# A change to a kernel

A Trainium2 kernel in raw Bass. Each change is traced through the code before it is run; then its result is given, and at the end why.

## The inputs

From the reference program:

~~~python
kernel_name = 'mk_recurrent_d2_jaxref_r8_923da4'
~~~

The reference program's inputs, by name, type and shape:

~~~text
L0_attn_x: float32 [16, 256, 128]
L0_attn_conv_w: float32 [128, 1, 4]
L0_attn_conv_b: float32 [128]
L0_attn_W_r: float32 [128, 128]
L0_attn_b_r: float32 [128]
L0_attn_W_i: float32 [128, 128]
L0_attn_b_i: float32 [128]
L0_attn_log_a: float32 [128]
L0_attn_W_out: float32 [128, 128]
L0_attn_gamma: float32 [128]
L0_ffn_ln1_g: float32 [128]
L0_ffn_ln1_b: float32 [128]
L0_ffn_w_qkv: float32 [128, 384]
L0_ffn_b_qkv: float32 [384]
L0_ffn_w_o: float32 [128, 128]
L0_ffn_b_o: float32 [128]
L0_ffn_ln2_g: float32 [128]
L0_ffn_ln2_b: float32 [128]
L0_ffn_gate_w: float32 [128, 8]
L0_ffn_gate_b: float32 [8]
L0_ffn_W1: float32 [8, 128, 512]
L0_ffn_b1: float32 [8, 512]
L0_ffn_W2: float32 [8, 512, 128]
L0_ffn_b2: float32 [8, 128]
L1_attn_qkv_w: float32 [384, 128]
L1_attn_q_norm_w: float32 [8]
L1_attn_q_norm_b: float32 [8]
L1_attn_k_norm_w: float32 [8]
L1_attn_k_norm_b: float32 [8]
L1_attn_proj_w: float32 [128, 128]
L1_attn_proj_b: float32 [128]
L1_ffn_w_gate: float32 [352, 128]
L1_ffn_w_up: float32 [352, 128]
L1_ffn_w_down: float32 [128, 352]
~~~

## The kernel

This version passes the check below. Parts that the changes do not touch are left out, as marked.

~~~python
from contextlib import ExitStack
import numpy as np
import concourse.bass as bass
from concourse import mybir
F32 = mybir.dt.float32
BF16 = mybir.dt.bfloat16
I32 = mybir.dt.int32
ALU = mybir.AluOpType
ACT = mybir.ActivationFunctionType
AX = mybir.AxisListType
P = 128
D = 128
# ... lines 13 to 16 left out
NT = 4
GROUP = NT * TILE
SEQS = GROUP // L
E = 8
# ... lines 21 to 42 left out
ROW = D + E
# ... lines 44 to 51 left out
MORE_COLS = (("before", P), ("centre_d", P), ("wo_t", P), ("iota", P), ("slot", NSLOT), ("row0", NSLOT), ("order", E),
             ("blocks", 32), ("code", 2), ("expert", 1), ("pick", 3))
MORE = {n: sum(w for _, w in MORE_COLS[:i]) for i, (n, _) in enumerate(MORE_COLS)}
NMORE = sum(w for _, w in MORE_COLS)
VECS = ["conv_w0", "conv_w1", "conv_w2", "conv_w3", "conv_b", "b_r", "b_i", "log_a", "ln1_g", "ln1_b",
        "b_q", "b_k", "ln2_g", "ln2_b", "qn_w", "qn_b", "kn_w", "kn_b", "b_o", "b_v"]
# ... lines 58 to 61 left out
ROWS_BC = ["b_o", "gamma", "proj_b"]
ROWI = {n: i for i, n in enumerate(ROWS_BC)}
class Steps:
    def __init__(self, eng, sem, start=0):
        self.eng, self.sem, self.base, self.n = eng, sem, start, 0
    def turn(self, base):
        self.base, self.n = base, 0
    def mark(self, ins):
        self.n += 1
        ins.then_inc(self.sem, 1)
    def sync(self):
        self.eng.wait_ge(self.sem, self.base + self.n)
    def link(self, ins):
        self.mark(ins)
        self.sync()
def tiles(g, n=NT):
    return bass.ds(g * NT, n)
def bc_last(t, n, w):
    return t[:, 0:n].unsqueeze(2).broadcast_to([P, n, w])
class Shared:
# ... lines 82 to 89 left out
    def sb(self, ctx, name, shape, dt=F32):
        return ctx.enter_context(self.nc.sbuf_tensor(self.name(name), shape, dt))
    def ps(self, ctx, name, shape, dt=F32):
        return ctx.enter_context(self.nc.psum_tensor(self.name(name), shape, dt))
    def v(self, name):
        i = VEC[name]
        return self.vec[:, i:i + 1]
    def m(self, name):
        return self.mat[:, MAT[name], :]
    def rowbc(self, name, n):
        return self.row[:, ROWI[name], :].unsqueeze(1).broadcast_to([P, n, D])
def build(nc, x, vecs, b1v, mats, w1, w2, b2, gate_w, rows, gate_b, w4, consts, more, out):
    with ExitStack() as top:
        S = Shared(nc)
        T = x.shape[0]
        S.NG, S.NSEQ, S.NTILE, S.out = T // GROUP, T // L, T // TILE, out
        S.q_scr = [nc.dram_tensor(f"q_scratch{l}", [SLOTS, DK, H, T], BF16).ap() for l in range(2)]
        S.k_scr = [nc.dram_tensor(f"k_scratch{l}", [SLOTS, DK, H, T], BF16).ap() for l in range(2)]
        S.hn_scr = nc.dram_tensor("hn_scratch", [T, D], F32).ap()
        S.w1_dram, S.w2_dram, S.w4_dram = w1, w2, w4
        S.y_scr = nc.dram_tensor("y_scratch", [2 * T, D], F32).ap()
        S.x_all = S.sb(top, "x_all", [P, S.NTILE, D])
        S.y_all = S.sb(top, "y_all", [P, S.NTILE, D])
        S.s_all = S.sb(top, "s_all", [P, S.NTILE, D])
        S.v_all = S.sb(top, "v_all", [P, S.NTILE, H, VW])
        S.ks = [S.sb(top, f"ks{u}", [P, H // 2, L], BF16) for u in range(2)]
        S.qs = [S.sb(top, f"qs{u}", [P, H // 2, L], BF16) for u in range(2)]
        S.neg_max = S.sb(top, "neg_max", [P, 2, 2, H // 2])
        S.max_rest = S.sb(top, "max_rest", [P, 2, 2, H // 4])
        S.max_parts = [S.sb(top, f"max_parts{i}", [P, 2, 2, 3, H // 4], BF16) for i in range(2)]
        S.max_rows = [S.sb(top, f"max_rows{i}", [3 * H // 2, L], BF16) for i in range(2)]
        S.exp_table = S.sb(top, "exp_table", [P, 1])
        S.vec = S.sb(top, "vec", [P, NVEC])
        S.mat = S.sb(top, "mat", [P, len(MATS), D])
        S.row = S.sb(top, "row", [P, len(ROWS_BC), D])
        S.gb_row = S.sb(top, "gb_row", [P, E])
        cst = S.sb(top, "cst", [P, 2, P])
        S.ident, S.center = (cst[:, i, :] for i in range(2))
        S.ident_b = S.sb(top, "ident_b", [P, P], BF16)
        S.m_half = S.sb(top, "m_half", [P, 8])
        S.eps_c = S.sb(top, "eps_c", [P, 1])
        S.quarter = S.sb(top, "quarter", [P, 1])
        S.one = S.sb(top, "one", [P, 1])
        S.cut = S.sb(top, "cut", [P, 1])
        S.hb_r = S.sb(top, "hb_r", [P, 1])
        S.hb_i = S.sb(top, "hb_i", [P, 1])
        S.c4 = S.sb(top, "c4", [P, 1])
        S.wgu_t = S.sb(top, "wgu_t", [P, 2, I2])
        S.wd_t = S.sb(top, "wd_t", [P, 3, D])
        S.stats_ready = S.sem("stats_ready")
        S.both_in = [S.sem("both_in0"), S.sem("both_in1")]
        S.operands_in = [[[S.sem(f"operands_in{layer}{u}{half}") for half in range(2)] for u in range(2)] for layer in range(2)]
        S.rows_in = [[S.sem(f"rows_in{layer}{half}") for half in range(2)] for layer in range(2)]
        S.first_full, S.first_free, S.first_split, S.first_steps = (
            [S.sem(f"{n}{layer}") for layer in range(2)] for n in ("first_full", "first_free", "first_split", "first_steps"))
        S.cst_in, S.w_in, S.mat_in, S.w4_in, S.moe_in = (
            S.sem(n) for n in ("cst_in", "w_in", "mat_in", "w4_in", "moe_in"))
        S.x_in = [S.sem(f"x_in{g}") for g in range(S.NG)]
        with ExitStack() as layer0:
            S.rows = S.sb(layer0, "rows", [P, S.NTILE, ROW])
            S.gw_sb = S.sb(layer0, "gw_sb", [P, E])
            S.gcol = S.sb(layer0, "gcol", [P, E])
            S.gshift = S.sb(layer0, "gshift", [P, E])
# ... lines 153 to 156 left out
            S.more = S.sb(layer0, "more", [P, NMORE])
            S.wo_g, S.xbias_g = S.sb(layer0, "wo_g", [P, ROW]), S.sb(layer0, "xbias_g", [P, E])
# ... lines 159 to 163 left out
            with nc.cleanup_on_exit():
                phase_pre0(S, x, vecs, b1v, mats, b2, gate_w, rows, gate_b, cst, consts, more)
# ... lines 166 to 188 left out
def fp4_round(eng, st, w, m, meanwhile=lambda: None):
    st.mark(eng.tensor_tensor(w, w, m, ALU.add))
# ... lines 191 to 195 left out
def fp4_scale(dve, st, nblk, amax, inv):
    st.link(dve.tensor_scalar(amax[:, 0:nblk], amax[:, 0:nblk], 1.0 / 6.0, 1e-12, ALU.mult, ALU.max))
    st.mark(dve.reciprocal(inv[:, 0:nblk], amax[:, 0:nblk]))
# ... lines 199 to 223 left out
def store_all_parts(sp, S, layer, parts, ready, stored):
    def store(g, u):
        cols = slice(g * GROUP, (g + 1) * GROUP)
        for part in range(3):
            sp.wait_ge(ready[part], g + 1)
            n, at = 3 - part, SLOT_OF[part]
            sp.dma_start(S.k_scr[layer][at:at + n, :, :, cols].rearrange("s d h t -> (d h) s t"),
                         parts[u][:, 1, part, :].unsqueeze(1).broadcast_to([P, n, GROUP])).then_inc(stored[u], 16)
# ... lines 232 to 243 left out
def load_operands(sp, S, layer, b, u, half):
    quarter = H // 4
    cols = bass.ds(b * L, L)
    for scr, dst in ((S.k_scr[layer], S.ks[u]), (S.q_scr[layer], S.qs[u])):
# ... lines 248 to 252 left out
def maximum_product(pe, S, bk, u, h, qt):
    rows = slice(side(h) * SIDE, side(h) * SIDE + PARTS_K)
    return pe.matmul(bk[:, qt * L:(qt + 1) * L], S.qs[u][rows, place(h), qt * P:(qt + 1) * P],
                     S.ks[u][rows, place(h), :], start=True, stop=True)
# ... lines 257 to 259 left out
        last = pe.transpose(turned[:, qt * P:(qt + 1) * P],
                            S.max_parts[half][:, qt].rearrange("p g k h -> p (g k h)"), S.ident_b[:])
    return last
def take_maximum(dve, S, bk, h):
    col = side(h) * (H // 4) + place(h) % (H // 4)
    return dve.tensor_reduce(S.neg_max[:, h // (H // 2), :, col:col + 1],
                             bk[:].rearrange("p (q t) -> p q t", t=L), AX.X, ALU.max, negate=True)
def split_maxima(pool, st, S, half):
    parts = S.max_parts[half]
    maxima = S.neg_max[:, half].rearrange("p q (g i) -> p q g i", g=2)
    ones = S.one[:].unsqueeze(2).unsqueeze(3).broadcast_to([P, 2, 2, H // 4])
    st.link(pool.tensor_tensor(parts[:, :, :, 0, :], maxima, ones, ALU.mult))
    pool.tensor_tensor(S.max_rest[:], maxima, parts[:, :, :, 0, :], ALU.subtract)
    st.link(pool.tensor_tensor(parts[:, :, :, 1, :], maxima, parts[:, :, :, 0, :], ALU.subtract))
    return pool.tensor_tensor(parts[:, :, :, 2, :], S.max_rest[:], parts[:, :, :, 1, :], ALU.subtract)
def queries_with_maxima(sp, S, layer, u, half):
    quarter = H // 4
    for g in range(2):
        at = g * SIDE + PARTS_K
        sp.dma_start(S.qs[u][at:at + 3, half * quarter:(half + 1) * quarter, :],
                     S.max_rows[half][g * 3 * quarter:(g + 1) * 3 * quarter, :]).then_inc(S.rows_in[layer][half], 16)
def first_products(pe, S, layer, banks, uses):
    for i in uses:
        bk, h = banks[i % 2], FIRST[i]
        if i >= 2:
            pe.wait_ge(S.first_free[layer], i - 1)
        if h is None:
            pe.wait_ge(S.first_split[layer], 1)
            last = turn_maxima(pe, S, bk, 0)
        else:
            if h % (H // 2) == 2:
                pe.wait_ge(S.operands_in[layer][0][h // (H // 2)], 64)
            for qt in range(2):
                last = maximum_product(pe, S, bk, 0, h, qt)
        last.then_inc(S.first_full[layer], 1)
def first_maxima(dve, S, layer, banks, uses):
    for i in uses:
        bk, h = banks[i % 2], FIRST[i]
        dve.wait_ge(S.first_full[layer], i + 1)
        if h is None:
            taken = dve.tensor_copy(S.max_rows[0][:], bk[0:3 * H // 2, 0:L // 2].bitcast(BF16))
        else:
            taken = take_maximum(dve, S, bk, h)
        taken.then_inc(S.first_free[layer], 1)
def first_split(pool, S, layer):
    pool.wait_ge(S.first_free[layer], 8)
    split_maxima(pool, Steps(pool, S.first_steps[layer]), S, 0).then_inc(S.first_split[layer], 1)
def first_queries(sp, S, layer):
    sp.wait_ge(S.first_free[layer], 13)
    queries_with_maxima(sp, S, layer, 0, 0)
def parts_free(eng, stored, g, u):
    eng.wait_ge(stored[u], (g - u) * (16 * STORES // 2) + 16)
def phase_pre0(S, x, vecs, b1v, mats, b2, gate_w, rows, gate_b, cst, consts, more):
    nc = S.nc
    NG = S.NG
    with ExitStack() as ctx:
        sb = lambda n, shape, dt=F32: S.sb(ctx, n, shape, dt)
        sem = S.sem
        two = lambda n, shape, dt=F32: [sb(f"{n}{u}", shape, dt) for u in range(2)]
        N_FIRST, N_MORE = 3, 7
        lna, gw = sb("lna", [P, 4]), sb("gw", [P, E])
        b2_in, b2_rest = sb("b2_in", [3 * E, D]), sb("b2_rest", [3 * E, D])
        b2_part = [sb(f"b2_part{i}", [3 * E, D], BF16) for i in range(3)]
        stats = sb("stats", [P, NT, 6])
        mv, ve, vr = two("mv", [P, NT, 2]), two("ve", [P, NT]), two("vr", [P, NT])
        rstd_x, rstd_h = two("rstd_x", [P, NT]), two("rstd_h", [P, NT])
        xn, hn, h1_t = two("xn", [P, NT, D]), sb("hn", [P, NT, D]), two("h1_t", [P, GROUP])
        parts, rest = two("parts", [P, 2, 3, GROUP], BF16), two("rest", [P, 2, GROUP])
        p_xn, p_hn, p_v, p_g = (S.ps(ctx, n, [P, 512]) for n in ("p_xn", "p_hn", "p_v", "p_g"))
        p_q, p_k = ([S.ps(ctx, f"{n}{u}", [P, 512]) for u in range(2)] for n in ("p_q", "p_k"))
        steps_dve, steps_pool = sem("steps_dve"), sem("steps_pool")
        names = ("var_ready", "rstd_x_ready", "rstd_h_ready", "xn_ready", "xn_turned", "xnt_ready", "xn_kept", "hn_ready",
                 "hn_turned", "ht_ready", "gates_in", "gates_kept", "qkv_done", "part1_ready", "rest_ready",
                 "part2_ready", "parts_ready", "v_kept")
        (var_ready, rstd_x_ready, rstd_h_ready, xn_ready, xn_turned, xnt_ready, xn_kept, hn_ready, hn_turned, ht_ready,
# ... lines 335 to 344 stand in the diff
        p_fold = p_k[1][:, 0:ROW]
        block = ctx.enter_context(nc.Block())
        def now(g):
            return slice(g * NT, (g + 1) * NT)
        def xn_t(g):
            return S.s_all[:, now(g), :].rearrange("p n c -> p (n c)")
        @block.sync
        def _(sp):
            x_v = x.rearrange("(t p) c -> p t c", p=P)
            sp.dma_start(cst[:], consts.rearrange("p (i n) -> p i n", n=P)).then_inc(S.cst_in, 16)
            for g in range(NG):
                if g == 2:
                    sp.wait_ge(S.mat_in, 16 * N_MORE)
                sp.dma_start(S.x_all[:, now(g), :], x_v[:, now(g), :]).then_inc(S.x_in[g], 16)
            for u in range(2):
                sp.sem_inc(stored[u], 16)
            sp.wait_ge(ks_set, 2)
            store_all_parts(sp, S, 0, parts, (part1_ready, part2_ready, parts_ready), stored)
        @block.gpsimd
        def _(pool):
            st = Steps(pool, steps_pool)
            def scales(g):
                u = g % 2
                pool.wait_ge(var_ready, g + 1)
                if g >= 2:
                    pool.wait_ge(xn_ready, g - 1)
                pool.tensor_tensor(rstd_x[u][:], ve[u][:], S.m_half[:, 0:NT], ALU.pow).then_inc(rstd_x_ready, 1)
                pool.wait_ge(rstd_x_ready, g + 1)
                st.link(pool.tensor_tensor(vr[u][:], rstd_x[u][:], rstd_x[u][:], ALU.mult))
                st.link(pool.tensor_tensor(vr[u][:], vr[u][:], mv[u][:, :, 1], ALU.mult))
                st.link(pool.tensor_tensor(vr[u][:], vr[u][:], S.eps_c[:].broadcast_to([P, NT]), ALU.add))
                if g >= 2:
                    pool.wait_ge(hn_ready, g - 1)
                pool.tensor_tensor(rstd_h[u][:], vr[u][:], S.m_half[:, 0:NT], ALU.pow).then_inc(rstd_h_ready, 1)
            def keep_xn(g):
                pool.wait_ge(xn_ready, g + 1)
                pool.tensor_tensor(S.rows[:, now(g), 0:D], xn[g % 2][:], S.rowbc("b_o", NT), ALU.add).then_inc(xn_kept, 1)
            def third_part(g):
                u = g % 2
                pool.wait_ge(part2_ready, g + 1)
                pool.tensor_tensor(parts[u][:, :, 2, :], rest[u][:], parts[u][:, :, 1, :], ALU.subtract
                                   ).then_inc(parts_ready, 1)
            pool.memset(S.m_half[:], -0.5).then_inc(small_set, 1)
            pool.memset(S.eps_c[:], EPS).then_inc(small_set, 1)
            pool.memset(S.quarter[:], 0.25).then_inc(small_set, 1)
            pool.memset(S.one[:], 1.0).then_inc(small_set, 1)
            pool.memset(S.cut[:], -ROUNDER)
            pool.memset(S.ones_b[:], 1.0).then_inc(small_set, 1)
            pool.memset(S.v_all[:], 1.0).then_inc(v_set, 1)
# ... lines 394 to 405 stand in the diff
                    first_split(pool, S, 0)
                if t >= 1:
                    third_part(t - 1)
        @block.vector
        def _(dve):
            st = Steps(dve, steps_dve)
            def statistics(g):
                u = g % 2
                dve.wait_ge(S.x_in[g], 16)
                for n in range(NT):
                    last = dve.bn_stats(stats[:, n, :], S.x_all[:, g * NT + n, :])
                st.link(last)
                if g >= 2:
                    dve.wait_ge(rstd_h_ready, g - 1)
                    dve.wait_ge(xn_ready, g - 1)
                for n in range(NT):
                    last = dve.bn_aggr(mv[u][:, n, :], stats[:, n, :])
                st.link(last)
                dve.tensor_scalar(ve[u][:], mv[u][:, :, 1], EPS, None, ALU.add).then_inc(var_ready, 1)
            def normalised(g):
                u = g % 2
                dve.wait_ge(rstd_x_ready, g + 1)
                if g >= 2:
                    dve.wait_ge(xn_turned, g - 1)
                    dve.wait_ge(xn_kept, g - 1)
                    dve.wait_ge(hn_ready, g - 1)
                for n in range(NT):
                    last = dve.tensor_scalar(xn[u][:, n, :], S.x_all[:, g * NT + n, :], mv[u][:, n, 0:1],
                                             rstd_x[u][:, n:n + 1], ALU.subtract, ALU.mult)
                last.then_inc(xn_ready, 1)
            def left_over(g):
                u = g % 2
                dve.wait_ge(part1_ready, g + 1)
                if g >= 2:
                    dve.wait_ge(parts_ready, g - 1)
                for i, (ps, bias) in enumerate(((p_q[u], "b_q"), (p_k[u], "b_k"))):
                    last = dve.scalar_tensor_tensor(rest[u][:, i, :], ps[:], S.v(bias), parts[u][:, i, 0, :],
                                                    ALU.add, ALU.subtract)
                last.then_inc(rest_ready, 1)
            def keep_gates(g):
# ... lines 446 to 472 stand in the diff
                sb2.link(dve.tensor_copy(b2_part[0][:], b2_in[:]))
                sb2.link(dve.tensor_tensor(b2_rest[:], b2_in[:], b2_part[0][:], ALU.subtract))
                sb2.link(dve.tensor_copy(b2_part[1][:], b2_rest[:]))
                sb2.link(dve.tensor_tensor(b2_part[2][:], b2_rest[:], b2_part[1][:], ALU.subtract))
                sb2.link(dve.tensor_scalar(S.b2_parts[:], b2_part[0][:], pick(0), None, ALU.mult))
                sb2.link(dve.scalar_tensor_tensor(S.b2_parts[:], b2_part[1][:], pick(1), S.b2_parts[:], ALU.mult, ALU.add))
                sb2.link(dve.scalar_tensor_tensor(S.b2_parts[:], b2_part[2][:], pick(2), S.b2_parts[:], ALU.mult, ALU.add))
            dve.memset(S.ks[0][:], 1.0).then_inc(ks_set, 1)
            statistics(0)
            statistics(1)
            normalised(0)
            dve.wait_ge(S.w_in, 16 * N_FIRST)
# ... lines 485 to 495 stand in the diff
                        second_bias_parts()
                    if t >= NG - 1:
                        first_maxima(dve, S, 0, (p_xn, p_hn), FIRST_A if t < NG else FIRST_B)
                    left_over(t - 1)
            first_maxima(dve, S, 0, (p_xn, p_hn), FIRST_C)
        @block.scalar
        def _(act):
            def second_norm(g):
                u = g % 2
                act.wait_ge(xn_ready, g + 1)
                act.wait_ge(rstd_h_ready, g + 1)
                if g:
                    act.wait_ge(hn_turned, g)
                for n in range(NT):
                    last = act.activation(hn[:, n, :], xn[u][:, n, :], ACT.Copy, scale=rstd_h[u][:, n:n + 1])
                last.then_inc(hn_ready, 1)
            def turned(g):
                u = g % 2
                act.wait_ge(xn_turned, g + 1)
                act.copy(xn_t(g), p_xn[:]).then_inc(xnt_ready, 1)
                act.wait_ge(hn_turned, g + 1)
                if g >= 2:
                    act.wait_ge(qkv_done, g - 1)
                act.activation(h1_t[u][:], p_hn[:], ACT.Identity, bias=S.v("ln1_b"), scale=S.v("ln1_g")
                               ).then_inc(ht_ready, 1)
            def first_part(g):
                u = g % 2
                act.wait_ge(qkv_done, g + 1)
                parts_free(act, stored, g, u)
                act.activation(parts[u][:, 0, 0, :], p_q[u][:], ACT.Identity, bias=S.v("b_q"))
                act.activation(parts[u][:, 1, 0, :], p_k[u][:], ACT.Identity, bias=S.v("b_k")).then_inc(part1_ready, 1)
                act.copy(S.v_all[:, now(g), :, 0:DK], p_v[:].rearrange("p (n h d) -> p n h d", h=H, d=DK)
                         ).then_inc(v_kept, 1)
            def second_part(g):
                u = g % 2
                act.wait_ge(rest_ready, g + 1)
                act.copy(parts[u][:, :, 1, :], rest[u][:]).then_inc(part2_ready, 1)
            def bcast(ap, n):
                return ap.rearrange("(o n) -> o n", o=1).broadcast_to([P, n])
            act.dma_start(S.vec[:], vecs).then_inc(S.w_in, 16)
            act.dma_start(S.gw_sb[:], gate_w).then_inc(S.w_in, 16)
            act.dma_start(S.more[:], more).then_inc(S.w_in, 16)
            act.dma_start(S.mat[:], mats).then_inc(S.mat_in, 16)
            act.dma_start(S.row[:], bcast(rows, len(ROWS_BC) * D)).then_inc(S.mat_in, 16)
            act.dma_start(S.gb_row[:], bcast(gate_b, E)).then_inc(S.mat_in, 16)
            act.dma_start(S.b1_rows[:], b1v).then_inc(S.mat_in, 16)
            for i in range(3):
                act.dma_start(b2_in[i * E:(i + 1) * E, :], b2).then_inc(S.mat_in, 16)
            sa = Steps(act, steps_act)
            second_norm(0)
            act.wait_ge(S.w_in, 16 * N_FIRST)
            turned(0)
            act.activation(lna[:, 0:1], S.v("log_a"), ACT.Exp, scale=-1.0).then_inc(exp_ready, 1)
            act.wait_ge(S.cst_in, 16)
            sa.mark(act.mul(S.hb_r[:], S.v("b_r"), 0.5))
            sa.mark(act.mul(S.hb_i[:], S.v("b_i"), 0.5))
            act.copy(S.ident_b[:], S.ident).then_inc(ident_ready, 1)
            act.wait_ge(v_set, 1)
            for t in range(NG + 1):
                if t + 1 < NG:
                    second_norm(t + 1)
                if t >= 1:
                    first_part(t - 1)
                if t + 1 < NG:
                    turned(t + 1)
                if t >= 1:
                    second_part(t - 1)
            act.wait_ge(base_ready, 1)
            sa.link(act.activation(lna[:, 3:4], lna[:, 2:3], ACT.Ln))
            sa.mark(act.mul(S.c4[:], lna[:, 3:4], 4.0))
            act.wait_ge(centred, 1)
            act.copy(S.mat[:, MAT["q1"]:MAT["k1"] + 1, :].rearrange("p i c -> p (i c)"), p_v[:, 0:2 * D])
            act.activation(S.exp_table[:], S.one[:], ACT.Exp)
        @block.tensor
        def _(pe):
            def turn_x(g):
                u = g % 2
                pe.wait_ge(xn_ready, g + 1)
                if g:
                    pe.wait_ge(xnt_ready, g)
                for n in range(NT):
                    last = pe.transpose(p_xn[:, n * P:(n + 1) * P], xn[u][:, n, :], S.ident)
                last.then_inc(xn_turned, 1)
            def turn_h(g):
                pe.wait_ge(hn_ready, g + 1)
                if g:
                    pe.wait_ge(ht_ready, g)
                for n in range(NT):
                    last = pe.transpose(p_hn[:, n * P:(n + 1) * P], hn[:, n, :], S.ident)
                last.then_inc(hn_turned, 1)
            def gate_columns(g):
                pe.wait_ge(xnt_ready, g + 1)
                if g:
                    pe.wait_ge(gates_kept, g)
                for n in range(NT):
                    last = pe.matmul(p_g[:, n * E:(n + 1) * E], S.s_all[:, g * NT + n, :], S.gcol[:],
                                     start=True, stop=True)
                last.then_inc(gates_in, 1)
            def qkv(g):
                u = g % 2
                pe.wait_ge(ht_ready, g + 1)
                if g >= 2:
                    pe.wait_ge(rest_ready, g - 1)
                pe.matmul(p_q[u][:], S.m("wq"), h1_t[u][:], start=True, stop=True)
                pe.matmul(p_k[u][:], S.m("wk"), h1_t[u][:], start=True, stop=True)
                if g:
                    pe.wait_ge(v_kept, g)
                for n in range(NT):
                    last = pe.matmul(p_v[:, n * D:(n + 1) * D], h1_t[u][:, n * P:(n + 1) * P], S.m("wv"),
                                     start=True, stop=True)
                last.then_inc(qkv_done, 1)
            pe.wait_ge(S.cst_in, 16)
            turn_x(0)
            pe.wait_ge(S.w_in, 16 * N_FIRST)
            pe.wait_ge(gate_scaled, 1)
# ... lines 611 to 628 stand in the diff
                if t + 1 < NG:
# ... lines 630 to 636 stand in the diff
                    first_products(pe, S, 0, (p_xn, p_hn), FIRST_A)
                gate_columns(t)
                qkv(t)
            first_products(pe, S, 0, (p_xn, p_hn), FIRST_B)
            pe.wait_ge(ident_ready, 1)
            pe.wait_ge(v_kept, NG)
            for i, name in enumerate(("q1", "k1")):
                last = pe.matmul(p_v[:, i * D:(i + 1) * D], S.m(name), S.center, start=True, stop=True)
            last.then_inc(centred, 1)
            first_products(pe, S, 0, (p_xn, p_hn), FIRST_C)
def phase_attention(S, layer):
    nc = S.nc
    NB = S.NSEQ
    HALF = H // 2
    with ExitStack() as ctx:
        sb = lambda n, shape, dt=F32: S.sb(ctx, n, shape, dt)
        sem = S.sem
        ks, qs = S.ks, S.qs
        vs = [sb(f"vs{u}", [P, 2, H, 2 * VW]) for u in range(2)]
        N_BANK, N_PR = 4, 4
        pr = [sb(f"pr{i}", [P, JT, L]) for i in range(N_PR)]
        max_rows = S.max_rows
        o_raw = sb("o_raw", [P, 2, L])
        o_rec, o_n, o_t = sb("o_rec", [P, 2 * 2 * JT, 2]), sb("o_n", [P, 2 * 2 * JT, 2, DK]), sb("o_t", [P, L])
        bank = [S.ps(ctx, f"bank{i}", [P, 512]) for i in range(N_BANK)]
        score = [S.ps(ctx, f"score{i}", [P, 2, L]) for i in range(2)]
        p_o = S.ps(ctx, "p_o", [P, 2, 512])
        operands_in = S.operands_in[layer]
        rows_in = S.rows_in[layer]
        o_set, v_cleared, v_copied = sem("o_set"), sem("v_cleared"), sem("v_copied")
        bank_full, bank_free, pr_free = sem("bank_full"), sem("bank_free"), sem("pr_free")
        score_full, exp_done = sem("score_full"), sem("exp_done")
        steps_split, steps_norm = sem("steps_split"), sem("steps_norm")
        parts_ready = sem("max_parts")
        o_moved, o_turned = sem("o_moved"), sem("o_turned")
        STEPS = 2 * HG
        WP = ROW if layer == 0 else D
        if layer == 0:
            stats, rstd = sb("stats", [P, 2, 6]), sb("rstd", [P, 2])
            mv, ve, x_now = ([sb(f"{n}{u}", [P] + shape) for u in range(2)]
                             for n, shape in (("mv", [2, 2]), ("ve", [2]), ("x_now", [2, ROW])))
            hn = [sb(f"hn{u}", [P, 2, D]) for u in range(2)]
            lg_raw = sb("lg_raw", [P, 2, E])
            stats_done, mv_done, var_ready, rstd_ready, hn_ready, lg_scaled = (
                sem(n) for n in ("stats_done", "mv_done", "var_ready", "rstd_ready", "hn_ready", "lg_scaled"))
            hn_kept = [sem("hn_kept0"), sem("hn_kept1")]
        else:
            NX = GROUP // BLK
            xw, xm = sb("xw", [P, GROUP]), sb("xm", [P, GROUP])
            amax_x, inv_x = sb("amax_x", [P, NX]), sb("inv_x", [P, NX])
            steps_x = sem("steps_x")
        block = ctx.enter_context(nc.Block())
        HALVES = 2 * STEPS
        MOVE0, MOVE1 = 5, 0
        LAG = 1
        NORM = ("divide", "turn", "project")
        AT = {1: [("rows", 1)], 2: [("norm", 0)], 3: [("norm", 1)], 4: [("norm", 2)]}
        BEFORE = {5: [("rows", 0)]}
        def of_next(what):
            return what[0] == "max" or what == ("rows", 0)
        def sequence_of(what, b):
            return b + 1 if of_next(what) else b - 1 if what[0] == "norm" else b
        def plan(s, maxima, norm):
            head = s // 2 * JT + s % 2
            uses = BEFORE.get(s, []) + [("max", head + 2), ("max", head)] + AT.get(s, [])
            return [x for x in uses if (maxima or not of_next(x)) and (norm or x[0] != "norm")]
        SEQ0 = [x for s in range(STEPS) for x in plan(s, True, False)]
        SEQ = [x for s in range(STEPS) for x in plan(s, True, True)]
        TURN = 4
        assert TURN * len(SEQ) % N_BANK == 0
        assert SEQ0[-1] == SEQ[-1] == ("max", H - 3)
        BASE1 = len(SEQ0)
        def base(b, kind):
            return 0 if kind == "start" else BASE1 + (b - 1) * len(SEQ)
        def bank_of(kind, v, i):
# ... lines 712 to 776 left out
        def _(pool):
# ... lines 778 to 783 left out
            st = Steps(pool, steps_split)
# ... lines 785 to 789 left out
            def rows_ready(c):
# ... lines 791 to 799 left out
                pool.tensor_tensor(lg_raw[:], x_now[u][:, :, D:ROW], rstd[:].unsqueeze(2).broadcast_to([P, 2, E]), ALU.mult
# ... lines 801 to 805 left out
                pool.tensor_tensor(S.logits[:, two, :], lg_raw[:], S.gshift[:].unsqueeze(1).broadcast_to([P, 2, E]), ALU.add
# ... lines 807 to 826 left out
        def _(dve):
            sn = Steps(dve, steps_norm)
# ... lines 829 to 840 left out
            def norm(c, u, use, bk, stage):
                dve.wait_ge(bank_full, use + 1)
                if NORM[stage] == "divide":
# ... lines 844 to 846 left out
                    dve.tensor_tensor(o_n[:], heads[:, :, :, 0:DK], o_rec[:].unsqueeze(3).broadcast_to([P, 2 * 2 * JT, 2, DK]),
# ... lines 848 to 859 left out
            def statistics(c, u, x_added):
                dve.wait_ge(bank_free, x_added)
                dve.sem_inc(S.stats_ready, 1)
                for n in range(2):
                    last = dve.bn_stats(stats[:, n, :], x_now[u][:, n, 0:D])
                last.then_inc(stats_done, 1)
# ... lines 866 to 873 left out
            def first_input():
                sx = Steps(dve, steps_x)
# ... lines 876 to 880 left out
            def seq(b, v, kind):
                u = v % 2
                for s, first, uses in steps(kind):
# ... lines 884 to 886 left out
                    if layer == 0 and kind != "start":
                        if s == 5:
                            statistics(b - 1, 1 - u, left(b, kind, ("norm", 2)))
# ... lines 890 to 901 left out
            if layer == 0:
                statistics(NB - 1, 1, base(NB - 1, "last") + len(LAST) + len(NORM) + N_BANK)
# ... lines 904 to 926 left out
        def _(pe):
# ... lines 928 to 930 left out
            def produce(c, u, use, bk, what, stage_before=None):
# ... lines 932 to 952 left out
                else:
                    pe.wait_ge(bank_free, stage_before)
                    for qt in range(2):
                        last = pe.matmul(bk[:, qt * WP:(qt + 1) * WP], o_t[:, qt * P:(qt + 1) * P],
                                         S.wo_g[:] if layer == 0 else S.m("proj"), start=True, stop=True)
                last.then_inc(bank_full, 1)
            def scores(b, u, s, maxima):
# ... lines 960 to 964 left out
                for k in range(2):
# ... lines 966 to 971 left out
                    for j in range(2):
                        h = hg * JT + 2 * k + j
                        rows = slice(side(h) * SIDE, side(h) * SIDE + SCORE_K)
                        scored = pe.matmul(score[k][:, j, :], ks[u][rows, place(h), kt * P:(kt + 1) * P],
# ... lines 976 to 1023 left out
def phase_moe(S):
    nc = S.nc
    N = S.NTILE
    with ExitStack() as ctx:
# ... lines 1028 to 1081 left out
        (gap_ready, exp_ready, sel_ready, counted, slots_matched, rows_matched, tiles_coded, rows_coded, spread, listed,
         indexed, weighed) = (
            sem(n) for n in ("gap_ready", "exp_ready", "sel_ready", "counted", "slots_matched", "rows_matched",
# ... lines 1085 to 1100 left out
        of_tile = lambda t: t[:].unsqueeze(2).broadcast_to([P, N, E])
        of_expert = lambda t: t.unsqueeze(1).broadcast_to([P, N, E])
        const = lambda n, w: S.more[:, MORE[n]:MORE[n] + w]
# ... lines 1104 to 1157 left out
        def _(dve):
            st = Steps(dve, steps)
# ... lines 1160 to 1166 left out
            st.mark(dve.memset(one8[:], 1.0))
            st.link(dve.memset(more_b[:], 1.0))
            st.mark(dve.memset(more_b[:, :, 0:1], 0.0))
# ... lines 1170 to 1178 left out
            st.link(dve.tensor_tensor(above[:], p_cnt.unsqueeze(1).broadcast_to([P, N, E]),
                                      const("blocks", N).unsqueeze(2).broadcast_to([P, N, E]), ALU.is_gt))
# ... lines 1181 to 1193 left out
            for c in range(N // CHUNK):
                now = chunk(c)
                shape = [P, 2, CHUNK, NSLOT]
                dve.tensor_tensor(by_slot[:, :, now, 0, :],
                                  const("row0", NSLOT).unsqueeze(1).unsqueeze(2).broadcast_to(shape),
                                  hi[:, :, now].unsqueeze(3).broadcast_to(shape), ALU.is_equal).then_inc(slots_matched, 1)
                shape = [P, 2, CHUNK, P]
                dve.tensor_tensor(by_row[:, :, now, :], const("iota", P).unsqueeze(1).unsqueeze(2).broadcast_to(shape),
                                  lo[:, :, now].unsqueeze(3).broadcast_to(shape), ALU.is_equal).then_inc(rows_matched, 1)
            per_slot = lambda t: t.unsqueeze(1).broadcast_to([P, NSLOT, E])
            slots = lambda t: t.unsqueeze(2).broadcast_to([P, NSLOT, E])
# ... lines 1205 to 1208 left out
            expert_row = S.more[0:3 * E, MORE["expert"]:MORE["expert"] + 1]
# ... lines 1210 to 1214 left out
            st.mark(dve.tensor_scalar(empty[:], pair[:], 0.0, float(4 * P * N), ALU.is_lt, ALU.mult))
            st.link(dve.tensor_scalar(pair_i[:], pair[:], 0.0, None, ALU.max))
            st.mark(dve.tensor_scalar(token_i[:], pair_i[:], 1, None, ALU.logical_shift_right))
            st.link(dve.tensor_tensor(to_i[:], pair[:], empty[:], ALU.add))
            dve.sem_inc(indexed, 1)
            dve.wait_ge(exp_ready, 1)
# ... lines 1221 to 1235 left out
            sc = Steps(dve, steps_conv)
# ... lines 1237 to 1240 left out
            def convolve_first(g):
# ... lines 1242 to 1246 left out
                sc.mark(tap(g, 1))
# ... lines 1248 to 1275 left out
            def keep_s(g):
# ... lines 1277 to 1280 left out
                for n in range(g * NT, (g + 1) * NT):
                    dve.scalar_tensor_tensor(S.s_all[:, n, :], S.s_all[:, n, :], rms[:, n % NT:n % NT + 1],
                                             S.row[:, ROWI["gamma"], :], ALU.mult, ALU.mult)
            work = {0: convolve_first, 1: convolve_last, 6: gate, 7: clip, 9: scale_input, 10: scan, 16: mean_squares,
                    18: keep_s}
            sw = Steps(dve, steps_w4)
            def round_weights(j):
                if j == 51:
                    dve.wait_ge(S.w4_in, 16)
                    sw.mark(fp4_largest(dve, w4, NWB, w4_amax))
# ... lines 1291 to 1293 left out
                elif j == 53:
                    sw.sync()
                    sw.mark(dve.tensor_scalar(w4_inv, w4_inv, 1.0 - 2.0 ** -24, None, ALU.mult))
                elif j == 54:
                    sw.sync()
                    sw.mark(dve.tensor_tensor(by_block(w4), by_block(w4), bc_last(w4_inv, NWB, BLK), ALU.mult))
                elif j == 57:
# ... lines 1301 to 1303 left out
                    sw.mark(dve.tensor_scalar(w4_m, w4_m, 1.5, 2.0 ** 22, ALU.max, ALU.mult))
                elif j == 61:
                    sw.sync()
                    sw.mark(dve.tensor_tensor(w4, w4, w4_m, ALU.add))
                elif j == 62:
                    sw.sync()
                    sw.mark(dve.tensor_tensor(w4, w4, w4_m, ALU.subtract))
# ... lines 1311 to 1324 left out
        def _(act):
# ... lines 1326 to 1372 left out
            act.activation(ex[:], gap[:], ACT.Exp).then_inc(exp_ready, 1)
            for c in range(N // CHUNK):
# ... lines 1375 to 1379 left out
                for k in range(2):
                    last = act.activation(by_slot[:, k, chunk(c), 0, :], by_slot[:, k, chunk(c), 0, :], ACT.Copy,
                                          scale=S.more[:, MORE["code"] + k:MORE["code"] + k + 1])
# ... lines 1383 to 1399 left out
        def _(pe):
# ... lines 1401 to 1433 left out
            def output(j):
# ... lines 1435 to 1439 left out
                pe.matmul(p_y[j % 2][:, 0:D], of_slot_b[:, j:j + 1].broadcast_to([3 * E, P]), S.b2_parts[:], start=True, stop=False)
# ... lines 1441 to 1490 left out
def phase_update(S):
    nc = S.nc
    NG = S.NG
    with ExitStack() as ctx:
        sb = lambda n, shape, dt=F32: S.sb(ctx, n, shape, dt)
        sem = S.sem
        both, both_in = S.both, S.both_in
# ... lines 1498 to 1509 left out
        names = ("acc_ready", "z_ready", "scaled", "x_ready", "var_ready", "normed", "rstd_ready", "xn_turned", "xt_ready",
                 "qkv_done", "raw_ready", "v_kept", "sq_ready", "head_var_ready", "head_std_ready", "nrm_ready",
                 "nrm_turned", "head_inverted", "nrm_t_ready", "shift_ready", "part1_ready", "rest_ready", "part2_ready", "parts_ready")
        (acc_ready, z_ready, scaled, x_ready, var_ready, normed, rstd_ready, xn_turned, xt_ready, qkv_done, raw_ready,
         v_kept, sq_ready, head_var_ready, head_std_ready, nrm_ready, nrm_turned, head_inverted, nrm_t_ready, shift_ready, part1_ready,
# ... lines 1515 to 1524 left out
        def _(sp):
# ... lines 1526 to 1529 left out
            def store(g):
                u, cols = g % 2, slice(g * GROUP, (g + 1) * GROUP)
                for part in range(3):
                    sp.wait_ge(ready[part], g + 1)
                    n, at = 3 - part, SLOT_OF[part]
                    sp.dma_start(S.k_scr[1][at:at + n, :, :, cols].rearrange("s d h t -> (d h) s t"),
                                 parts[u][:, 1, part, :].unsqueeze(1).broadcast_to([P, n, GROUP])).then_inc(stored[u], 16)
# ... lines 1537 to 1553 left out
        def _(pool):
            st = Steps(pool, steps_pool)
# ... lines 1556 to 1576 left out
        def _(dve):
            st = Steps(dve, steps_dve)
            def k_centre(g):
# ... lines 1580 to 1583 left out
                dve.sem_inc(shift_ready, 1)
# ... lines 1585 to 1632 left out
            def head_norms(g):
# ... lines 1634 to 1636 left out
                for i in K_THEN_Q:
                    by_head = lambda t: t.rearrange("p n (d h) -> p n d h", h=H)
                    dve.tensor_tensor(by_head(nrm[:, :, i, :]), by_head(raw[g % 2][:, :, i * D:(i + 1) * D]),
                                      head_std[:, :, i, :].unsqueeze(2).broadcast_to([P, NT, DK, H]), ALU.mult
                                      ).then_inc(nrm_ready, 1)
            def statistics(g):
                dve.wait_ge(x_ready, g + 1)
                for n in range(NT):
                    last = dve.bn_stats(stats[:, n, :], S.x_all[:, g * NT + n, :])
                st.link(last)
                if g:
                    dve.wait_ge(rstd_ready, g)
                for n in range(NT):
                    last = dve.bn_aggr(mv[:, n, :], stats[:, n, :])
                st.link(last)
                dve.tensor_scalar(ve[:], mv[:, :, 1], EPS, None, ALU.add).then_inc(var_ready, 1)
            def turn(a, b, c, d):
# ... lines 1654 to 1673 left out
                if a is not None:
                    statistics(a)
# ... lines 1676 to 1679 left out
        def _(act):
            def first_part(g):
                u = g % 2
                act.wait_ge(shift_ready, g + 1)
# ... lines 1684 to 1751 left out
        def _(pe):
            def qkv(g):
                pe.wait_ge(normed, g + 1)
                if g:
                    pe.wait_ge(xt_ready, g)
                for n in range(NT):
                    last = pe.transpose(p_x[:, n * P:(n + 1) * P], S.y_all[:, g * NT + n, :], S.ident)
                last.then_inc(xn_turned, 1)
                pe.wait_ge(xt_ready, g + 1)
                if g:
                    pe.wait_ge(v_kept, g)
                w = S.mat[:, MAT["q1"]:MAT["v1"] + 1, :].rearrange("p i c -> p (i c)")
                for n in range(NT):
                    last = pe.matmul(p_qkv[:, n, 0:3 * D], xn_t[:, n * P:(n + 1) * P], w, start=True, stop=True)
                last.then_inc(qkv_done, 1)
# ... lines 1767 to 1774 left out
            def turn(a, b, c, d):
                if b is not None:
                    qkv(b)
# ... lines 1778 to 1785 left out
def phase_ffn1(S):
    nc = S.nc
    NG = S.NG
    with ExitStack() as ctx:
# ... lines 1790 to 1799 left out
        p_gate, p_up = (S.ps(ctx, n, [P, 2, 512]) for n in ("p_gate", "p_up"))
# ... lines 1801 to 1845 left out
        def _(dve):
            sx, sh = Steps(dve, steps_x), Steps(dve, steps_h)
# ... lines 1848 to 1853 left out
            def largest_input(g):
                if g > 1:
                    sx.sync()
                sx.mark(fp4_largest(dve, source(g), NX, amax_x))
            def scale_input(g):
# ... lines 1859 to 1861 left out
                sx.mark(dve.tensor_scalar(inv_x[:], inv_x[:], 1.0 - 2.0 ** -24, None, ALU.mult))
# ... lines 1863 to 1866 left out
            def round_input(g):
# ... lines 1868 to 1870 left out
                sx.mark(fp4_value(dve, xw[:], NX, amax_x, source(g)))
                sx.sync()
                dve.sem_inc(xq_ready, 1)
            def turn(g, first, last):
# ... lines 1875 to 1881 left out
                sh.mark(fp4_largest(dve, hv[:], NH, amax_h[g % 2]))
# ... lines 1883 to 1922 left out
        def _(act):
# ... lines 1924 to 1926 left out
            def silu(g, i):
                act.wait_ge(gate_full, g * 2 + i + 1)
                act.wait_ge(up_free, g * 2 + i)
                act.activation(pair_cols(hg, i), p_gate[:, :, 0:I2], ACT.Silu).then_inc(gate_ready, 1)
# ... lines 1931 to 1965 left out
        def _(pe):
# ... lines 1967 to 1974 left out
            def gate_up(g, pair):
                for i, (free, dst, full) in enumerate(((gate_ready, p_gate, gate_full), (up_free, p_up, up_full))):
# ... lines 1977 to 2009 left out
def layout(inputs):
# ... lines 2011 to 2018 left out
    vecs = np.stack([cw[:, 0], cw[:, 1], cw[:, 2], cw[:, 3], a[L0 + "conv_b"], a[L0 + "b_r"], a[L0 + "b_i"],
                     a[L0 + "log_a"], a[F0 + "ln1_g"], a[F0 + "ln1_b"], dh(a[F0 + "b_qkv"][0:D]),
                     dh(a[F0 + "b_qkv"][D:2 * D]), a[F0 + "ln2_g"], a[F0 + "ln2_b"], heads(a[L1 + "q_norm_w"]),
                     heads(a[L1 + "q_norm_b"]), heads(a[L1 + "k_norm_w"]), heads(a[L1 + "k_norm_b"]), a[F0 + "b_o"],
# ... lines 2023 to 2036 left out
    rows = np.concatenate([a[F0 + "b_o"], a[L0 + "gamma"], a[L1 + "proj_b"]])
# ... lines 2038 to 2041 left out
    every = lambda t: np.broadcast_to(f32(t), (P, len(t)))
    parts = {
        "before": f32(np.triu(np.ones((P, P)), 1) - 1.0),
        "centre_d": eye - f32(1.0 / D),
        "wo_t": a[F0 + "w_o"].T[:, by_tile],
# ... lines 2047 to 2055 left out
    more = np.concatenate([parts[n] for n, _ in MORE_COLS], axis=1)
    got = dict(x=x, vecs=vecs, b1=b1, mats=mats, w1=w1, w2=w2, b2=a[F0 + "b2"],
               gate_w=a[F0 + "gate_w"], rows=rows, gate_b=a[F0 + "gate_b"],
               w4=w4, consts=consts, more=more)
# ... lines 2060 to 2071 left out
~~~

## The check

Each version is built for the chip and then run in the instruction-level simulator with its race detector on. The run must end, and the outputs must be finite and agree with the reference within bounds. A version can fail by a data race, a semaphore race, a deadlock, NaN or inf, wrong values, a read of memory that it has not written, or a refusal by the build. The simulator fills memory that was never written with NaN and refuses most reads of bytes that still belong to an earlier tile.

## Change 1, to the kernel above

~~~diff
--- before.py
+++ after.py
@@ -335,10 +335,10 @@
          gates_in, gates_kept, qkv_done, part1_ready, rest_ready, part2_ready, parts_ready, v_kept) = (
             sem(n) for n in names)
         stored = [sem("stored0"), sem("stored1")]
-        (small_set, v_set, ks_set, exp_ready, base_ready, ident_ready, gate_scaled, gate_done, gcol_ready, shift_ready, wo_ready,
+        (small_set, v_set, ks_set, exp_ready, base_ready, ident_ready, gate_scaled, gate_done, gcol_ready, wo_ready,
          bias_ready, fold_done, v_folded, row_ready, centred) = (
             sem(n) for n in ("small_set", "v_set", "ks_set", "exp_ready", "base_ready", "ident_ready", "gate_scaled", "gate_done",
-                             "gcol_ready", "shift_ready", "wo_ready", "bias_ready", "fold_done", "v_folded", "row_ready",
+                             "gcol_ready", "wo_ready", "bias_ready", "fold_done", "v_folded", "row_ready",
                              "centred"))
         steps_fold, steps_b2, steps_act = sem("steps_fold"), sem("steps_b2"), sem("steps_act")
         p_gate = p_g[:, 2 * NT * E:2 * NT * E + 4 * E].rearrange("p (i e) -> p i e", e=E)
@@ -394,12 +394,11 @@
             pool.wait_ge(small_set, 5)
             scales(0)
             scales(1)
+            pool.wait_ge(row_ready, 1)
+            keep_xn(0)
             for t in range(NG + 1):
                 if t + 2 < NG:
                     scales(t + 2)
-                if t == 0:
-                    pool.wait_ge(row_ready, 1)
-                    keep_xn(0)
                 if t + 1 < NG:
                     keep_xn(t + 1)
                 if t == NG:
@@ -446,27 +445,27 @@
                 dve.wait_ge(gates_in, g + 1)
                 dve.tensor_tensor(S.rows[:, now(g), D:ROW], p_g[:, 0:NT * E].rearrange("p (n e) -> p n e", e=E),
                                   S.xbias_g[:].unsqueeze(1).broadcast_to([P, NT, E]), ALU.add).then_inc(gates_kept, 1)
+            sf = Steps(dve, steps_fold)
             def fold_gate():
                 dve.wait_ge(gate_done, 1)
                 dve.tensor_copy(S.gcol[:], p_gate[:, 0, :]).then_inc(gcol_ready, 1)
                 dve.wait_ge(S.mat_in, 16 * N_MORE)
-                dve.tensor_tensor(S.gshift[:], p_gate[:, 1, :], S.gb_row[:], ALU.add).then_inc(shift_ready, 1)
+                dve.tensor_tensor(S.gshift[:], p_gate[:, 1, :], S.gb_row[:], ALU.add)
                 dve.tensor_copy(S.wo_g[:, 0:D], S.m("wo")).then_inc(wo_ready, 1)
-                sf = Steps(dve, steps_fold)
+                dve.wait_ge(fold_done, 1)
+                dve.tensor_copy(S.wo_g[:, D:ROW], p_gate[:, 2, :]).then_inc(wo_ready, 1)
+                dve.tensor_copy(S.xbias_g[:], p_gate[:, 3, :]).then_inc(bias_ready, 1)
+                dve.wait_ge(v_folded, 1)
+                dve.tensor_tensor(S.row[:, ROWI["b_o"], :], S.row[:, ROWI["b_o"], :], p_fold[:, 0:D], ALU.add
+                                  ).then_inc(row_ready, 1)
+                dve.wait_ge(bias_ready, 1)
+                sf.mark(dve.tensor_tensor(S.xbias_g[:], S.xbias_g[:], p_fold[:, D:ROW], ALU.add))
+            def small_tables():
+                dve.memset(S.ks[1][:], 1.0).then_inc(ks_set, 1)
                 dve.wait_ge(exp_ready, 1)
                 sf.link(dve.tensor_scalar(lna[:, 1:2], lna[:, 0:1], 1.0, None, ALU.add))
                 dve.reciprocal(lna[:, 2:3], lna[:, 1:2]).then_inc(base_ready, 1)
                 dve.tensor_copy(S.before_b[:], S.more[:, MORE["before"]:MORE["before"] + P])
-                dve.memset(S.ks[1][:], 1.0).then_inc(ks_set, 1)
-                dve.wait_ge(fold_done, 1)
-                dve.tensor_copy(S.wo_g[:, D:ROW], p_gate[:, 2, :]).then_inc(wo_ready, 1)
-                dve.tensor_copy(S.xbias_g[:], p_gate[:, 3, :]).then_inc(bias_ready, 1)
-                dve.wait_ge(v_folded, 1)
-                dve.wait_ge(bias_ready, 1)
-                sf.mark(dve.tensor_tensor(S.xbias_g[:], S.xbias_g[:], p_fold[:, D:ROW], ALU.add))
-                dve.tensor_tensor(S.row[:, ROWI["b_o"], :], S.row[:, ROWI["b_o"], :], p_fold[:, 0:D], ALU.add
-                                  ).then_inc(row_ready, 1)
-                sf.sync()
             def second_bias_parts():
                 sb2 = Steps(dve, steps_b2)
                 pick = lambda i: S.more[0:3 * E, MORE["pick"] + i:MORE["pick"] + i + 1]
@@ -485,11 +484,14 @@
             dve.tensor_scalar(gw[:], S.gw_sb[:], S.v("ln2_g"), None, ALU.mult).then_inc(gate_scaled, 1)
             normalised(1)
             fold_gate()
-            for t in range(NG + 1):
-                if 0 < t and t + 1 < NG:
+            statistics(2)
+            for t in range(1, NG + 1):
+                if t + 1 < NG:
                     normalised(t + 1)
                 if t + 2 < NG:
                     statistics(t + 2)
+                if t == 1:
+                    small_tables()
                 if t >= 1:
                     keep_gates(t - 1)
                     if t == 1:
@@ -611,18 +613,16 @@
             pe.matmul(p_gate[:, 0, :], S.more[:, MORE["centre_d"]:MORE["centre_d"] + P], gw[:], start=True, stop=True)
             pe.matmul(p_gate[:, 1, :], S.v("ln2_b").broadcast_to([P, P]), S.gw_sb[:], start=True, stop=True
                       ).then_inc(gate_done, 1)
-            turn_h(0)
-            pe.wait_ge(S.mat_in, 16 * N_MORE)
-            qkv(0)
             pe.wait_ge(gcol_ready, 1)
-            pe.wait_ge(shift_ready, 1)
             pe.matmul(p_gate[:, 2, :], S.more[:, MORE["wo_t"]:MORE["wo_t"] + P], S.gcol[:], start=True, stop=True)
             pe.matmul(p_gate[:, 3, :], S.v("b_o").broadcast_to([P, P]), S.gcol[:], start=True, stop=True
                       ).then_inc(fold_done, 1)
+            turn_h(0)
+            pe.wait_ge(S.mat_in, 16 * N_MORE)
+            pe.wait_ge(wo_ready, 2)
+            pe.matmul(p_fold, S.v("b_v").broadcast_to([P, P]), S.wo_g[:], start=True, stop=True).then_inc(v_folded, 1)
+            qkv(0)
             turn_x(1)
-            pe.wait_ge(wo_ready, 2)
-            pe.wait_ge(bias_ready, 1)
-            pe.matmul(p_fold, S.v("b_v").broadcast_to([P, P]), S.wo_g[:], start=True, stop=True).then_inc(v_folded, 1)
             turn_h(1)
             gate_columns(0)
             for t in range(1, NG):
@@ -630,7 +630,7 @@
                     turn_x(t + 1)
                     turn_h(t + 1)
                 if t == 1:
-                    pe.wait_ge(row_ready, 1)
+                    pe.wait_ge(steps_fold, 1)
                 if t == NG - 1:
                     pe.wait_ge(xnt_ready, NG)
                     pe.wait_ge(ht_ready, NG)
~~~

### Trace

1. The diff, hunk by hunk.
- Hunk 1 drops the semaphore `shift_ready`.
- Hunk 2 (pool) moves `row_ready` and `keep_xn(0)` ahead of the loop, so `scales(2)` now follows them.
- Hunk 3 (vector) drops the `shift_ready` increment and hoists `sf`. In `fold_gate` the row add comes before the `xbias_g` add, and the final `sf.sync()` is gone. The `lna`, `before_b` and `ks[1]` work moves to `small_tables`.
- Hunk 4 (vector) runs `statistics(2)` straight after `fold_gate`, starts the loop at t=1, and calls `small_tables()` there before `keep_gates(0)`.
- Hunk 5 (tensor) issues the matmuls into `p_gate[:, 2]` and `p_gate[:, 3]` right after `gcol_ready`. The `p_fold` matmul moves ahead of `qkv(0)`, and the waits on `shift_ready` and `bias_ready` are removed.
- Hunk 6 (tensor) changes `row_ready` to `steps_fold` at t=1.

2. Hunk 1: is the dropped name still used? The printed phase has one increment and two listings of it, all removed, plus the wait on PE, also removed. The `shift_ready` in `phase_update` is that phase's own name. No dangling reference is visible.

3. Hunk 2: can the pool block? It does `scales(0)`, `scales(1)`, then `wait_ge(row_ready, 1)`. The vector engine reaches the row add after `statistics(0)`, `statistics(1)`, `normalised(0)`, `normalised(1)`, `gate_done`, `mat_in`, `fold_done` and `v_folded`. `normalised(1)` needs `rstd_x_ready` 2, which `scales(1)` gives before the pool waits. `v_folded` needs PE past `turn_h(0)`, thus `hn_ready` 1 from ACT, which needs `rstd_h_ready` 1 from `scales(0)`. `fold_done` comes from PE before `turn_h(0)`, and `wo_ready` 2 follows `fold_done` on the vector engine. No cycle appears. The x load for g=2 waits for `mat_in` only, so `statistics(2)` gets its data.

4. Later trips. At t=0 the pool's `scales(2)` needs `var_ready` 3 from `statistics(2)`, which comes after `fold_gate`; its waits are `rstd_h_ready` 1 and `xn_ready` 1, both met. At t=1 `normalised(2)` needs `rstd_x_ready` 3, `xn_turned` 1, `xn_kept` 1 and `hn_ready` 1, all reachable. `statistics(3)` needs `rstd_h_ready` 2. The pool's `scales(3)` then waits for `var_ready` 4 and `hn_ready` 2, and ACT's `second_norm(1)` needs only `hn_turned` 1. The middle and last trips keep their former shape, so the pipeline drains.

5. Hunk 3: who orders `xbias_g`? The copy increments `bias_ready`, the vector engine waits for it, and then the add marks `steps_fold` to 1. `small_tables` links at n=2 and waits for 2, so `keep_gates(0)` reads `xbias_g` after that add has finished. `lna[:, 0:1]` is guarded by `exp_ready`; ACT issues that Exp after `turned(0)`, which depends on nothing in `small_tables`. `ks_set` still reaches 2 before the SP stores.

6. `p_fold` is `p_k[1][:, 0:ROW]`. Could `qkv(1)` write that bank while the vector engine reads it? At t=1 PE waits `steps_fold` 1, marked by the `xbias_g` add. The row add, the other reader, was issued earlier on the same engine; the Trainium skill describes VectorE's queue as strict FIFO, so this pair looks covered. `qkv(0)` writes `p_q[0]`, `p_k[0]` and `p_v`, other banks than `p_k[1]`.

7. The removed `shift_ready` wait. `p_gate` is a slice of `p_g`, a `[P, 512]` F32 tensor: 2 KiB per partition, one bank. With NT=4 and E=8 its four columns groups are 64..71, 72..79, 80..87 and 88..95. The vector engine runs
`dve.tensor_copy(S.gcol[:], p_gate[:, 0, :]).then_inc(gcol_ready, 1)`, then `dve.wait_ge(S.mat_in, 16 * N_MORE)`, then
`dve.tensor_tensor(S.gshift[:], p_gate[:, 1, :], S.gb_row[:], ALU.add)`.
PE runs `pe.wait_ge(gcol_ready, 1)` and then the matmuls into `p_gate[:, 2, :]` and `p_gate[:, 3, :]`.
What orders the read of columns 72..79 with the write of 80..87? `gcol_ready` precedes both. `mat_in` delays the read but not PE, which meets its own `mat_in` wait only after `turn_h(0)`. `fold_done` is waited for after the gshift read was issued, so it orders nothing here. The pair is open in both directions.

8. Do disjoint columns save it? Both operands cover all 128 partitions of one bank, so all four quadrants coincide. The PSUM page of the Trainium skill states that a TensorE write and a VectorE read of one bank and quadrant at once raise `PSUM_COLLISION`, at different addresses too, and that software must guard by bank and quadrant. Column disjointness therefore does not close the question; it remains a bank conflict that nothing orders. The value itself would survive a purely address-based view, since `start=True` clears bits and not data.

9. The removed `bias_ready` wait on PE. `dve.tensor_copy(S.xbias_g[:], p_gate[:, 3, :])` reads bank `p_g` after the copy that brings `wo_ready` to 2. PE goes on from `wo_ready` 2 to `p_fold`, `qkv(0)`, `turn_x(1)`, `turn_h(1)` and `gate_columns(0)`, which writes `p_g[:, 0:32]`. For g=0 it waits only `xnt_ready` 1. `turn_x(1)` waits `xn_ready` 2 and `turn_h(1)` waits `hn_ready` 2 and `ht_ready` 1; `xn_ready` 2 comes before `fold_gate`, and ACT takes nothing from the bias copy. So this second pair in the same bank also has no ordering edge, though the distance in time is large.

10. The `wo_g` operand of the moved matmul: both halves are counted by `wo_ready` 2, `S.v("b_v")` arrives with `w_in`, which PE has awaited. ROW is 136 columns, within one bank. Nothing is wrong there. The row add reads `b_o` after `mat_in` and writes it in place; its pool reader waits `row_ready`.

11. Weighing: no deadlock, stale operand or illegal form was found. The first fault met is the gshift read of `p_g` against the matmuls into `p_gate[:, 2]` and `p_gate[:, 3]`, with the `gate_columns(0)` pair behind it. The missing edge exists on every schedule. The forecast is a report of a PSUM bank conflict between the tensor and vector engines; the remaining doubt is whether the detector judges by bank or by bytes.

Verdict before the run: it fails with a data race (chance of passing: 10 in 100).

### Result

The version failed with a data race.

~~~text
PsumBankConflict: PSUM bank conflict (core 0): PE WRITE(p_g_114) and the earlier DVE READ(p_g_114) both use PSUM bank 3, partitions 0-31, and nothing orders them: the earlier instruction is DVE instruction #30 and engine PE is only synchronized with DVE instructions through #29.
Prior Instruction I-343 : DVE TensorTensor wait:S[mat_in_57]>=112 out=[dt.float32@gshift_71_set:[[8, 128], [1, 8]]] in=[dt.float32@p_g_114_set+72:[[512, 128], [1, 8]], dt.float32@gb_row_19_set:[[8, 128], [1, 8]]] op=AluOpType.add 
Current Instruction I-772 :  PE Matmult wait:S[gcol_ready_149]>=1 out=[dt.float32@p_g_114_set+80:[[512, 128], [1, 8]]] in=[dt.float32@gcol_70_set:[[8, 128], [1, 8]], dt.float32@more_76_set+256:[[702, 128], [1, 128]]] start_tensor_calc=True stop_tensor_calc=True tile_size=(128, 128) tile_position=(0, 0) 
~~~

## Trying a fix

Step 7 found it: I-343, DVE #30, is the `gshift` read at p_g_114+72; I-772 writes +80; `gcol_ready` covers only #29. The read must move behind `fold_done`, keeping the early products. Step 9's pair needs `bias_ready` before `gate_columns(0)`.

~~~diff
--- before.py
+++ after.py
@@ -451,8 +451,8 @@
                 dve.tensor_copy(S.gcol[:], p_gate[:, 0, :]).then_inc(gcol_ready, 1)
                 dve.wait_ge(S.mat_in, 16 * N_MORE)
-                dve.tensor_tensor(S.gshift[:], p_gate[:, 1, :], S.gb_row[:], ALU.add)
                 dve.tensor_copy(S.wo_g[:, 0:D], S.m("wo")).then_inc(wo_ready, 1)
                 dve.wait_ge(fold_done, 1)
                 dve.tensor_copy(S.wo_g[:, D:ROW], p_gate[:, 2, :]).then_inc(wo_ready, 1)
+                dve.tensor_tensor(S.gshift[:], p_gate[:, 1, :], S.gb_row[:], ALU.add)
                 dve.tensor_copy(S.xbias_g[:], p_gate[:, 3, :]).then_inc(bias_ready, 1)
                 dve.wait_ge(v_folded, 1)
@@ -625,4 +625,5 @@
             turn_x(1)
             turn_h(1)
+            pe.wait_ge(bias_ready, 1)
             gate_columns(0)
             for t in range(1, NG):
~~~

`fold_done` puts both fold products before the `gshift` read, and `bias_ready`, raised by a later vector copy, puts that read before `gate_columns(0)`. The products only clear bits elsewhere in the bank, so columns 72 to 79 keep their data. The bias copy needs only `fold_done`, so the new wait closes no cycle. The remaining risk is a hidden fault in the moved tables or in the wait for `steps_fold`; a pass is likely. Chance of passing: 88 in 100.

The patched version passed the check.

The pass shows that no fault is left that the check reports. The patched version was not run on a chip, and the `bias_ready` hunk was not tested alone.

The patch cures the fault. The early products stay; it gives up overlap of bank 3's vector reads with the fold products and `gate_columns(0)`.

- "covers only #29": PE is synchronised through #29.
- "needs only `fold_done`": `mat_in` is also waited for first.

## Why change 1 failed

The rule, from the PSUM page of the Trainium skill and the message alike, is that two engines on one bank and quadrant need an order even at disjoint columns. In the first kernel `pe.wait_ge(shift_ready, 1)` gave that edge to the `S.gshift` read, and `pe.wait_ge(bias_ready, 1)` gave it to the `xbias_g` copy.

On a chip, an overlap raises `PSUM_COLLISION` and can give the read wrong data, by the PSUM page. How often the two would overlap was not run.

The trace in hindsight. Steps 7 and 8 decided it: they hold on the columns, the bank and the missing edge.

Step 4 is false where it says that `second_norm(1)` "needs only `hn_turned` 1": it also waits for `xn_ready` 2 and `rstd_h_ready` 2. Both are reachable, so its conclusion stands.

The doubt in step 11, bank or bytes, is settled: the checker judges by bank. Step 9's second pair, the `xbias_g` copy against `gate_columns(0)`, is real in the failing code by its waits, but the message does not name it. The patched version orders it by `bias_ready`. Step 6's cover of the row add by the later mark is consistent with the patched version's pass; that pass settles nothing about the chip.

To carry over. When a semaphore wait before a PSUM write is dropped, list every read or write by another engine in the same bank and quadrant, disjoint columns included, and find for each one a wait that orders it before the PSUM write or after it. An increment on an earlier read of that bank does not cover a read issued after it.
